# A change to a kernel

A Trainium2 kernel in Tile. Each change is traced through the code before it is run; then its result is given, and at the end why.

## The inputs

From the reference program:

~~~python
kernel_name = 'mk_decoder_postln_d2_seqx_r4_f333b7'
~~~

The reference program's inputs, by name, type and shape:

~~~text
x: float32 [4, 512, 512]
ctx_1024: float32 [4, 512, 256]
fside_BxSx2_0: float32 [4, 512, 2]
L0_attn_Wq: float32 [512, 512]
L0_attn_bq: float32 [512]
L0_attn_Wk: float32 [512, 512]
L0_attn_bk: float32 [512]
L0_attn_Wv: float32 [512, 512]
L0_attn_bv: float32 [512]
L0_attn_Wo: float32 [512, 512]
L0_attn_bo: float32 [512]
L0_xattn_Wq: float32 [128, 256]
L0_xattn_bq: float32 [128]
L0_xattn_Wk: float32 [128, 256]
L0_xattn_bk: float32 [128]
L0_ffn_down_w: float32 [512, 256]
L0_ffn_down_b: float32 [256]
L0_ffn_up_w: float32 [256, 512]
L0_ffn_up_b: float32 [512]
L0_ffn_router_w: float32 [512, 8]
L0_ffn_router_b: float32 [8]
L0_ffn_shared_w1: float32 [256, 256]
L0_ffn_shared_b1: float32 [256]
L0_ffn_shared_w2: float32 [256, 256]
L0_ffn_shared_b2: float32 [256]
L0_ffn_core_w: float32 [512, 512]
L0_ffn_core_b: float32 [512]
L0_ffn_e0_w1: float32 [256, 256]
L0_ffn_e0_b1: float32 [256]
L0_ffn_e0_w2: float32 [256, 256]
L0_ffn_e0_b2: float32 [256]
L0_ffn_e1_w1: float32 [256, 512]
L0_ffn_e1_b1: float32 [512]
L0_ffn_e1_w2: float32 [512, 256]
L0_ffn_e1_b2: float32 [256]
L0_ffn_e2_w1: float32 [256, 768]
L0_ffn_e2_b1: float32 [768]
L0_ffn_e2_w2: float32 [768, 256]
L0_ffn_e2_b2: float32 [256]
L0_ffn_e3_w1: float32 [256, 1024]
L0_ffn_e3_b1: float32 [1024]
L0_ffn_e3_w2: float32 [1024, 256]
L0_ffn_e3_b2: float32 [256]
L0_ffn_e4_w1: float32 [256, 256]
L0_ffn_e4_b1: float32 [256]
L0_ffn_e4_w2: float32 [256, 256]
L0_ffn_e4_b2: float32 [256]
L0_ffn_e5_w1: float32 [256, 512]
L0_ffn_e5_b1: float32 [512]
L0_ffn_e5_w2: float32 [512, 256]
L0_ffn_e5_b2: float32 [256]
L0_ffn_e6_w1: float32 [256, 768]
L0_ffn_e6_b1: float32 [768]
L0_ffn_e6_w2: float32 [768, 256]
L0_ffn_e6_b2: float32 [256]
L0_ffn_e7_w1: float32 [256, 1024]
L0_ffn_e7_b1: float32 [1024]
L0_ffn_e7_w2: float32 [1024, 256]
L0_ffn_e7_b2: float32 [256]
L1_attn_Wqkv: float32 [512, 3072]
L1_attn_Wo: float32 [2048, 512]
L1_xattn_Wq: float32 [512, 512]
L1_xattn_Wkv: float32 [256, 1024]
L1_xattn_Wout: float32 [512, 512]
L1_xattn_bout: float32 [512]
L1_ffn_w_gate: float32 [2048, 512]
L1_ffn_w_up: float32 [2048, 512]
L1_ffn_w_down: float32 [512, 2048]
~~~

## The kernel

This version passes the check below. Parts that the changes do not touch are left out, as marked.

~~~python
from contextlib import ExitStack
import numpy as np
import concourse.bass as bass
import concourse.tile as tile
from concourse import mybir
# ... lines 6 to 11 stand in the diff
PSUM = bass.MemoryType.PSUM
P = 128
B, S, F = 4, 512, 512
T = B * S
CTX = 256
L = 256
HID = [256, 512, 768, 1024, 256, 512, 768, 1024]
N_EXP = len(HID)
COST_LAMBDA = 1e-07
H1 = 16
D1 = 128
INNER = 2048
LN_EPS = 1e-05
Q_EPS = 1e-05
MASK_NEG = -2.3819763e38
ROUND = 12582912.0
TWO_PI_HI = 6.28125
TWO_PI_LO = float(np.float64(2 * np.pi) - 6.28125)
# ... lines 30 to 36 stand in the diff
R_BV, R_BO, R_CORE, R_UP, R_OUT = range(5)
def _constants():
    c = np.zeros((P, N_CONST), np.float32)
    r = np.arange(P)
    c[r, C_ID + r] = 1.0
    c[r ^ 1, C_PERM + r] = 1.0
    c[:, C_MASK:C_MASK + P] = np.where(r[None, :] > r[:, None], np.float32(MASK_NEG), np.float32(0.0))
    e = np.arange(N_EXP)
    c[:, C_LT:C_LT + 64] = (e[None, :] < e[:, None]).astype(np.float32).reshape(1, 64)
    c[:, C_COST:C_COST + 8] = np.float32(COST_LAMBDA) * np.array([2 * L * h for h in HID], np.float32)
    c[:, C_EVEN] = (r // 16) % 2 == 0
    c[:, C_ODD] = (r // 16) % 2 == 1
    c[:, C_ROW0] = r % 32 == 16
    c[:, C_ROW1] = r % 32 == 0
    c[:, C_SEL:C_SEL + P] = r[:, None] % 32 == r[None, :] % 16
    half = 4
    freqs = np.float32(10000.0) ** (-np.arange(half, dtype=np.float32) / np.float32(half))
    f = freqs[(r % 8) // 2]
    c[:, C_FC] = f
# ... lines 56 to 70 stand in the diff
    wp = ctx.enter_context(tc.tile_pool(name="weights", bufs=10))
    xp = ctx.enter_context(tc.tile_pool(name="resid", bufs=1))
    cp = ctx.enter_context(tc.tile_pool(name="const", bufs=1))
# ... lines 74 to 79 stand in the diff
        pools.clear()
        for name, (bufs, space) in space_of.items():
            kind = {"space": PSUM} if space else {}
            pools[name] = held.enter_context(tc.tile_pool(name=name, bufs=bufs, **kind))
    WIDE = {"pp": (1, False), "ps_s": (3, True), "ps_t": (2, True), "ps_m": (3, True)}
    ctx.callback(held.close)
    V, A, G, PE = nc.vector, nc.scalar, nc.gpsimd, nc.tensor
    def act(tag, free, bufs=1, dtype=F32):
        return ap.tile([P, *free], dtype, tag=tag, name=tag, bufs=bufs)
    def tmp(dtype=F32):
        return tp.tile([P, 512], dtype, tag="tmp", name="tmp")
    def small(n, tag, bufs=2):
        return sp.tile([P, n], F32, tag=tag, name=tag, bufs=bufs)
    def prob(tag, free, bufs, dtype=F32):
        return pools["pp"].tile([P, *free], dtype, tag=tag, name=tag, bufs=bufs)
    def pss():
        return pools["ps_s"].tile([P, 512], F32, tag="s", name="ps_s")
    def pst(dtype=F32):
        if "ps_t" not in pools:
            return psm(dtype)
        return pools["ps_t"].tile([P, 512], dtype, tag="t", name="ps_t")
    def psm(dtype=F32):
        return pools["ps_m"].tile([P, 512], dtype, tag="m", name="ps_m")
    def psb():
        return pools["ps_b"].tile([P, 2, 512], F32, tag="b", name="ps_b")
    def weight(free=(2048,), dtype=F32):
        return wp.tile([P, *free], dtype, tag="w", name="w")
    def load(src, free):
        w = weight(free)
        nc.sync.dma_start(w, src)
        return w
    def rows(w):
        return w.rearrange("(k p) n -> p k n", p=P)
    def tk(t):
        return slice(t * P, (t + 1) * P)
    def cols(b):
        return slice(b * S, (b + 1) * S)
    def mm(ps, lhs, rhs):
        n = len(lhs)
        for i, (x, y) in enumerate(zip(lhs, rhs)):
            PE.matmul(ps, lhsT=x, rhs=y, start=(i == 0), stop=(i == n - 1))
    kc = cp.tile([P, N_CONST], F32, tag="kc", name="kc")
    nc.sync.dma_start(kc, a["k_cols"])
    bc = cp.tile([P, N_COLS], F32, tag="bc", name="bc")
    nc.sync.dma_start(bc, a["b_cols"])
    pos_of = cp.tile([2 * B, P], F32, tag="pos_of", name="pos_of")
    nc.sync.dma_start(pos_of, a["k_pos"])
    ident = kc[:, C_ID:C_ID + P]
    perm = kc[:, C_PERM:C_PERM + P]
    causal_mask = kc[:, C_MASK:C_MASK + P]
    identb = cp.tile([P, P], BF16, tag="identb", name="identb")
    V.tensor_copy(identb, ident)
    ones = cp.tile([P, P], F32, tag="ones", name="ones")
    G.memset(ones, 1.0)
    def bias_row(i):
        t = ap.tile([P, 512], F32, tag="bias", name="bias", bufs=2)
        nc.sync.dma_start(t, a["b_rows"][i].partition_broadcast(P))
        return t
    def load_xt(b):
        xt = act("xT", [4, S])
        nc.sync.dma_start(xt, rows(a["xT"])[:, :, cols(b)])
        return xt
    xt0 = load_xt(0)
    w_q = load(rows(a["L0_attn_Wq"]), (4, F))
    w_k = load(rows(a["L0_attn_Wk"]), (4, F))
    w_v = load(rows(a["L0_attn_Wv"]), (4, F))
    bv = bias_row(R_BV)
    w_o = load(rows(a["L0_attn_Wo"]), (4, F))
    bo = bias_row(R_BO)
    X = []
    for t in range(T // P):
# ... lines 151 to 156 stand in the diff
    def layernorm(b):
        mv = small(8, "mv")
        for i in range(4):
            st = sp.tile([P, 6], F32, tag="bn", name="bn")
            V.bn_stats(st, X[4 * b + i])
            V.bn_aggr(mv[:, 2 * i:2 * i + 2], st)
        rstd = small(4, "rstd")
        A.activation(rstd, mv.rearrange("p (t s) -> p t s", s=2)[:, :, 1], AF.Sqrt, bias=LN_EPS)
        V.reciprocal(rstd, rstd)
        for i in range(4):
            x = X[4 * b + i]
            V.tensor_scalar(x, x, mv[:, 2 * i:2 * i + 1], rstd[:, i:i + 1], ALU.subtract, ALU.mult)
    def transposed(b):
        xt = act("xT", [4, S])
        for k in range(4):
            pt = pst()
            for t in range(4):
                PE.transpose(pt[:, tk(t)], X[4 * b + t][:, tk(k)], ident)
            if k % 2:
                V.tensor_copy(xt[:, k, :], pt)
            else:
                A.copy(xt[:, k, :], pt)
        return xt
    def softmax_scores(q, k, causal=False):
        ps, sums, nmax = [], small(4, "sums", 3), small(4, "nmax", 3)
# ... lines 182 to 193 left out
    def softmax_transposed(scored, causal=False):
        ps, sums = scored
# ... lines 196 to 200 left out
        for c in range(4):
            lo = c if causal else 0
            pt = pst()
# ... lines 204 to 212 left out
    def pipelined(heads, first, second):
        held = None
        for h in heads:
            got = first(h)
            if held is not None:
                second(*held)
            held = (h, got)
        second(*held)
    def add_projection(b, lhs, rhs):
        for t in range(4):
            ps = psm()
            mm(ps, [x[:, tk(t)] for x in lhs], rhs)
            V.tensor_tensor(X[4 * b + t], X[4 * b + t], ps, ALU.add)
    def chunks(w):
        return [w[:, k, :] for k in range(w.shape[1])]
    def l0_attn(xt0):
        open_pools({"pp": (1, False), "ps_s": (4, True), "ps_t": (2, True), "ps_m": (2, True)})
        scale = 1.0 / float(np.sqrt(8.0))
        pairs = [(b, m) for b in range(B) for m in range(4)]
        st, qk, acc, soft, turned = {"xt": xt0}, {}, {}, {}, {}
# ... lines 233 to 271 left out
        def normalise(n, qi):
            probs, sums, _ = soft[n]
# ... lines 274 to 277 left out
        def turn(n, qi, i):
            if (n, i) not in turned:
                turned[n, i] = prob(f"PT{i}", [4, S], 1)
            p, pt = soft[n][0][qi, i], pst()
            for c in range(4):
                PE.transpose(pt[:, tk(c)], p[:, tk(c)], ident)
            dst = turned[n, i][:, :, tk(qi)]
            src = pt.rearrange("p (c q) -> p c q", c=4)
            if i:
                A.copy(dst, src)
            else:
                V.tensor_copy(dst, src)
        def values(n):
# ... lines 291 to 294 left out
            for c in range(4):
                for i in range(2):
                    h = 2 * m + i
                    PE.matmul(av[half(i), :], lhsT=st["v"][:, c, 64 * h:64 * h + 64],
                              rhs=turned[n, i][:, c, :], start=(c == 0), stop=(c == 3))
            A.copy(st["ft"][:, m, :], av)
            del turned[n, 0], turned[n, 1], soft[n]
        N = len(pairs)
        for n in range(2):
            for step in range(4):
                project(n, step)
# ... lines 306 to 311 left out
        for n, (b, m) in enumerate(pairs):
            for step in range(4):
                turn(n, step, 0)
                if n + 1 < N:
                    scores(n + 1, step)
                turn(n, step, 1)
                if n + 2 < N:
                    project(n + 2, step)
                if n + 1 < N and step:
# ... lines 321 to 326 stand in the diff
            if m == 3:
                if b + 1 < B:
                    prep_values(b + 1)
                add_projection(b, chunks(st["ft"]), chunks(w_o))
                layernorm(b)
    l0_attn(xt0)
    open_pools(WIDE)
    def load_ctx(b):
        c = prob("ctx", [2, S], 1)
        nc.sync.dma_start(c, rows(a["ctxT"])[:, :, cols(b)])
        return c
    def l0_xattn(b):
        c = load_ctx(b)
        q, k = prob("q", [S], 3), prob("k", [S], 3)
        ps = psm()
        mm(ps, chunks(w_x0[:, 0]), chunks(c))
        V.tensor_scalar(q, ps, bc[:, B_XQ:B_XQ + 1], None, ALU.add)
        ps = psm()
        mm(ps, chunks(w_x0[:, 1]), chunks(c))
        A.activation(k, ps, AF.Identity, bias=bc[:, B_XK:B_XK + 1])
        scored = softmax_scores(q, k)
        xt = transposed(b)
# ... lines 349 to 362 left out
        pos = ap.tile([2 * B, S], F32, tag="bias", name="pos", bufs=2)
        for b in range(B):
            nc.sync.dma_start(pos[2 * b:2 * b + 2, :], a["posT"][:, cols(b)])
        ps = psm()
        PE.matmul(ps, lhsT=pos_of, rhs=pos, start=True, stop=True)
        sine(turns[0], ps, kc[:, C_FC:C_FC + 1], float(np.pi / 2))
        sine(turns[1], ps, kc[:, C_FS:C_FS + 1], 0.0)
    def load_ffn0():
        core = load(rows(a["L0_ffn_core_w"]), (4, F))
# ... lines 372 to 374 left out
        nc.sync.dma_start(down, rows(a["L0_ffn_down_w"]))
        nc.sync.dma_start(up, rows(a["L0_ffn_up_w"]))
        rw = cp.tile([P, 4, N_EXP], F32, tag="rw", name="rw")
        nc.sync.dma_start(rw, rows(a["L0_ffn_router_w"]))
        rb = cp.tile([P, N_EXP], F32, tag="rb", name="rb")
        nc.sync.dma_start(rb, a["L0_ffn_router_b"].partition_broadcast(P))
        return core, down, up, rw, rb
    def load_expert(e):
        name = f"L0_ffn_e{e}" if e < N_EXP else "L0_ffn_shared"
        hid = HID[e] if e < N_EXP else L
        n1, n2 = 2 * hid, hid // P * L
        if n1 + n2 <= 2048:
            w = weight()
            w1, w2 = w[:, :n1], w[:, n1:n1 + n2]
        else:
            w1, w2 = weight()[:, :n1], weight()[:, :n2]
        w1 = w1.rearrange("p (k n) -> p k n", k=2)
        w2 = w2.rearrange("p (k n) -> p k n", n=L)
        nc.sync.dma_start(w1, rows(a[name + "_w1"]))
        nc.sync.dma_start(w2, rows(a[name + "_w2"]))
        return w1, w2
    core_w, down_w, up_w, rw, rb = load_ffn0()
    order = [N_EXP, *range(N_EXP)]
# ... lines 398 to 552 stand in the diff
            V.scalar_tensor_tensor(y[0:64], ps[64:128], scale, sin[64:128], ALU.mult, ALU.mult)
            V.scalar_tensor_tensor(y[64:128], ps[0:64], scale, sin[0:64], ALU.mult, ALU.mult)
            G.tensor_tensor(dst, x, y, ALU.add)
        heads = [(b, h) for b in range(B) for h in range(H1)]
        st, qs, ks, ps_q, ps_sm = {}, {}, {}, {}, {}
        def prep_values(b):
            v = prob("v", [4, F], 1)
            for t in range(4):
                ps = psm()
                mm(ps, [st["xt"][:, k, tk(t)] for k in range(4)], chunks(wv))
                A.copy(v[:, t, :], ps)
            st["v"] = v
        def keys(n):
            b, h = heads[n]
            if h % 4 == 0:
                ps = psm()
                mm(ps, [wk[:, k, tk(h // 4)] for k in range(4)], chunks(st["xt"]))
                ks[b, h // 4] = prob("k", [S], 3)
                rope(ks[b, h // 4], ps, 1.0)
# ... lines 572 to 593 left out
        def normalise(n, qi):
            probs, sums, _ = ps_sm[n]
# ... lines 596 to 598 left out
        def turn(n, c):
            probs = ps_sm[n][0]
            pt = pst()
            for qi in range(c, 4):
                PE.transpose(pt[:, tk(qi)], probs[qi][:, tk(c)], ident)
            sb = prob("PT", [S], 6)
            if c % 2:
                V.tensor_copy(sb[:, c * P:], pt[:, c * P:])
            else:
                A.copy(sb[:, c * P:], pt[:, c * P:])
            return sb
# ... lines 610 to 633 left out
        for n, (b, h) in enumerate(heads):
# ... lines 635 to 637 left out
            for i in range(4):
                qi = 3 - i
                if n + 1 < N:
                    scores(n + 1, qi)
                if n + 2 < N:
                    queries(n + 2, i)
                pts.append(turn(n, i))
                if n + 1 < N and i:
                    normalise(n + 1, qi + 1)
            values(n, pts)
            if n + 1 < N:
# ... lines 649 to 654 stand in the diff
                layernorm(b)
                if b + 1 < B:
                    prep_values(b + 1)
    quant = {}
    EARLY, MIDDLE, LATE = range(3)
    def quantized(plan, name, n, sums_at, rounds_at):
        src = rows(a[name])
        per = 2048 // n
        got = {}
        def chunk(c):
            got["w"] = load(src[:, per * c:per * (c + 1), :], (per, n))
        def half(w, i):
            return w.rearrange("p k n -> p (k n)")[:, 1024 * i:1024 * i + 1024]
        def add_up(c, i):
            if c == 0 and i == 0:
                got["part"] = small(8, "part", 1)
            V.tensor_reduce(got["part"][:, 2 * c + i:2 * c + i + 1], half(got["w"], i), AX.X, ALU.add,
                            apply_absolute_value=True)
        def scale_of():
            row = small(1, "one", 8)
            V.tensor_reduce(row, got["part"], AX.X, ALU.add)
            ps = pst()
            PE.matmul(ps[:, :1], lhsT=ones, rhs=row, start=True, stop=True)
            scale = cp.tile([P, 1], F32, tag=f"ws_{name}", name="ws")
            V.tensor_scalar(scale, ps[:, :1], 1.0 / (F * INNER), Q_EPS, ALU.mult, ALU.add)
            got["inv"] = cp.tile([P, 1], F32, tag=f"wi_{name}", name="wi")
            V.reciprocal(got["inv"], scale)
            wq = got["wq"] = [weight((2 * per, n), BF16) for _ in range(2)]
# ... lines 683 to 695 left out
    def l1_xattn():
        even, odd = kc[:, C_EVEN:C_EVEN + 1], kc[:, C_ODD:C_ODD + 1]
        mask = (even, odd)
        one_row = (kc[:, C_ROW0:C_ROW0 + 1], kc[:, C_ROW1:C_ROW1 + 1])
        st, qk, pts, avs, kept, vv, maxes = {}, {}, {}, {}, {}, [], []
        def strip(i):
            return slice(32 * i, 32 * i + 32)
        def load_batch(b):
            own = weight((4, S))
# ... lines 705 to 713 left out
        def turn_residual(b, k):
            if k == 0:
                st["xt"] = act("xT", [4, S])
            pt = psm()
# ... lines 718 to 739 left out
        def rotate(what):
            cos, sin = st["rope"]
# ... lines 742 to 758 left out
        def row_maxes(g, qi, half, s):
            at = maxes[g % 2][:, qi, :].rearrange("p (i c) -> p i c", c=32)
            V.tensor_reduce(at[:, 2 * half:2 * half + 2, 16 * (1 - g % 2)], s, AX.X, ALU.max, negate=True)
        def turn_maxes(g):
            pt, q = psm(), qk["q", g]
# ... lines 764 to 792 left out
        def invert_sums():
            pt = psm()
# ... lines 795 to 797 left out
            of = pt.rearrange("p (q i u c) -> p q i u c", q=4, u=2, c=16)
# ... lines 799 to 855 left out
        for name, n, steps in (("L1_ffn_gateT", INNER, (2, 19)), ("L1_ffn_upT", INNER, (35, 52)),
                               ("L1_ffn_downT", F, (68, 110))):
            quantized(plan, name, n, *steps)
        def begin(i):
# ... lines 860 to 874 left out
        def run():
# ... lines 876 to 883 left out
            N = 32 * B
            for step in range(min(x for x, _ in todo), max(x for x, _ in todo) + 1):
                ahead, now, past = step + 5, step, step - 1
                for half in range(2):
                    if 0 <= ahead < N:
                        s1 = psb()
                        first_pass(ahead // 4, ahead % 4, half, s1)
                    if 0 <= now < N:
                        s2 = psb()
                        second_pass(now // 4, now % 4, 1 - half, s2)
                    if 0 <= ahead < N:
                        row_maxes(ahead // 4, ahead % 4, half, s1)
                    if 0 <= now < N:
                        exponentials(now // 4, now % 4, 1 - half, s2)
                    if half == 0:
                        for f, args in todo.get((step, EARLY), ()):
                            f(*args)
                        if 0 <= past < N:
                            values(past // 4, past % 4)
                        for f, args in todo.get((step, MIDDLE), ()):
                            f(*args)
                for f, args in todo.get((step, LATE), ()):
# ... lines 906 to 912 stand in the diff
        wg, sg = quant["L1_ffn_gateT"]
        wu, su = quant["L1_ffn_upT"]
        wd, sd = quant["L1_ffn_downT"]
        def quantize(x, scratch, xq, s):
            V.tensor_reduce(s, x, AX.X, ALU.max, apply_absolute_value=True)
            V.tensor_scalar(s, s, 1.0 / 127.0, Q_EPS, ALU.mult, ALU.add)
            inv = small(1, "one", 8)
            V.reciprocal(inv, s)
            V.tensor_scalar(scratch, x, inv, ROUND, ALU.mult, ALU.add)
            A.activation(xq, scratch, AF.Copy, bias=-ROUND)
        def flipped(dst, src, n):
            for c in range(n // 4):
                pt = pst(BF16)
                for i in range(4):
                    PE.transpose(pt[:, tk(i)], src[:, tk(4 * c + i)], identb)
                V.tensor_copy(dst[:, 4 * c:4 * c + 4, :], pt.rearrange("p (k n) -> p k n", k=4))
        def first(t):
            s = small(1, "one", 8)
            xq, xqt = tmp(BF16), prob("q", [4, P], 3, BF16)
            quantize(X[t], tmp(), xq, s)
            flipped(xqt, xq, 4)
            gs, us = small(1, "one", 8), small(1, "one", 8)
            V.tensor_tensor(gs, s, sg, ALU.mult)
            V.tensor_tensor(us, s, su, ALU.mult)
            h = [prob("P", [512], 8) for _ in range(4)]
            for n in range(4):
                pg, pu = pss(), psm()
                nn = slice(512 * n, 512 * n + 512)
                mm(pg, chunks(xqt), [w[:, nn] for w in wg])
                mm(pu, chunks(xqt), [w[:, nn] for w in wu])
                g = tmp()
                A.activation(g, pg, AF.Silu, scale=gs)
                V.scalar_tensor_tensor(h[n], pu, us, g, ALU.mult, ALU.mult)
            return h
        def second(t, h):
            part, s, inv = small(4, "part4"), small(1, "one", 8), small(1, "one", 8)
            for n in range(4):
                V.tensor_reduce(part[:, n:n + 1], h[n], AX.X, ALU.max, apply_absolute_value=True)
            V.tensor_reduce(s, part, AX.X, ALU.max)
            V.tensor_scalar(s, s, 1.0 / 127.0, Q_EPS, ALU.mult, ALU.add)
            V.reciprocal(inv, s)
            hq = prob("v", [4, 512], 1, BF16)
            for n in range(4):
                V.tensor_scalar(h[n], h[n], inv, ROUND, ALU.mult, ALU.add)
                A.activation(hq[:, n, :], h[n], AF.Copy, bias=-ROUND)
            hqt = act("attnT", [16, P], dtype=BF16)
            flipped(hqt, hq.rearrange("p n c -> p (n c)"), 16)
            po = psm()
            mm(po, chunks(hqt), wd)
            ds = small(1, "one", 8)
            V.tensor_tensor(ds, s, sd, ALU.mult)
            V.scalar_tensor_tensor(X[t], po, ds, X[t], ALU.mult, ALU.add)
            if t % 4 == 3:
                layernorm(t // 4)
                for i in range(4):
                    nc.sync.dma_start(out[tk(t - 3 + i), :], X[t - 3 + i])
        pipelined(range(T // P), first, second)
    l1_ffn()
def _layout(inp):
    f = {k: np.asarray(v) for k, v in inp.items()}
    d = {"x": f["x"].reshape(T, F)}
    d["xT"] = d["x"].T
    d["ctxT"] = f["ctx_1024"].reshape(T, CTX).T
    d["posT"] = f["fside_BxSx2_0"].reshape(T, 2).T
    for n in ("Wq", "Wk", "Wv", "Wo"):
        d[f"L0_attn_{n}"] = f[f"L0_attn_{n}"]
    d["L0_xattn_WqT"], d["L0_xattn_WkT"] = f["L0_xattn_Wq"].T, f["L0_xattn_Wk"].T
    for n in ("down_w", "up_w", "router_w", "router_b", "shared_w1", "shared_w2", "core_w"):
        d[f"L0_ffn_{n}"] = f[f"L0_ffn_{n}"]
    for e in range(N_EXP):
        for n in ("w1", "w2"):
            d[f"L0_ffn_e{e}_{n}"] = f[f"L0_ffn_e{e}_{n}"]
    for n in ("L1_attn_Wqkv", "L1_attn_Wo", "L1_xattn_Wq", "L1_xattn_Wkv", "L1_xattn_Wout"):
        d[n] = f[n]
    for n in ("gate", "up", "down"):
        d[f"L1_ffn_{n}T"] = f[f"L1_ffn_w_{n}"].T
    along = [f["L0_attn_bq"], f["L0_attn_bk"], f["L0_xattn_bq"], f["L0_xattn_bk"], f["L0_ffn_down_b"]]
    along += [f[f"L0_ffn_e{e}_b1"] for e in range(N_EXP)] + [f["L0_ffn_shared_b1"]]
# ... lines 991 to 996 stand in the diff
def build(arrays):
    import concourse.bacc as bacc
    nc = bacc.Bacc("TRN2", target_bir_lowering=False, num_devices=1)
    args = {k: nc.dram_tensor(f"in_{k}", v.shape, mybir.dt.from_np(v.dtype), kind="ExternalInput").ap()
            for k, v in arrays.items()}
    out = nc.dram_tensor("out_0", (T, F), F32, kind="ExternalOutput").ap()
    with tile.TileContext(nc) as tc:
        decoder_kernel(tc, args, out)
    return nc
def kernel(**inputs):
# ... lines 1007 to 1010 left out
    return r.results[0]["out_0"].reshape(B, S, F)
~~~

## The check

Each version is built for the chip and then run in the instruction-level simulator with its race detector on. The run must end, and the outputs must be finite and agree with the reference within bounds. A version can fail by a data race, a semaphore race, a deadlock, NaN or inf, wrong values, a read of memory that it has not written, or a refusal by the build. The simulator fills memory that was never written with NaN and refuses most reads of bytes that still belong to an earlier tile. Tile gives a tile its slot at its first write; tiles of one tag take their slots in the order in which the code first writes them, while other ready work may be reordered; a deadlock over slots is found when the kernel is built. The race detector takes semaphore waits and drains, with what follows from them, as order. Queue order serves between TensorE's matmuls and transposes, except in the row-tile case below; on another engine it does not order a compute instruction's write after an earlier compute instruction's read, whatever the distance. It also counts as data races, when nothing orders them, two engines on one PSUM bank and 32-partition quadrant, reads included; two matmuls from different row tiles of one tiling mode into one bank and quadrant; and two Pool instructions in which different Q7 cores both read or both write the same 16 partitions, the cores being counted from each operand's start partition. A wait on an engine's compute instruction covers its earlier compute instructions. Most reads of SBUF or PSUM bytes last written under another tensor's name are refused, padding included.

## Change 1, to the kernel above

~~~diff
--- before.py
+++ after.py
@@ -6,6 +6,7 @@
 from concourse._compat import with_exitstack
 F32 = mybir.dt.float32
 BF16 = mybir.dt.bfloat16
+I32 = mybir.dt.int32
 AF = mybir.ActivationFunctionType
 ALU = mybir.AluOpType
 AX = mybir.AxisListType
@@ -30,7 +31,9 @@
 PI_IN = 3.1415925
 C_ID, C_PERM, C_MASK, C_LT, C_COST, C_EVEN, C_ODD, C_FC, C_FS, C_B2W, C_ROW0, C_ROW1, C_SEL = (
     0, 128, 256, 384, 448, 456, 457, 458, 459, 460, 461, 462, 463)
-N_CONST = 591
+C_BELOW, C_BASE = 591, 719
+N_CONST = 727
+ROOM, BLOCK, MORE = T, 512, 384
 B_Q, B_K, B_XQ, B_XK, B_DOWN, B_E1 = 0, 4, 8, 9, 10, 12
 N_HCH = sum(HID) // P
 N_COLS = B_E1 + N_HCH + L // P
@@ -56,15 +59,15 @@
     c[:, C_FS] = np.where(r % 2 == 0, -f, f)
     c[:N_EXP, C_B2W] = 1.0
     c[N_EXP, C_B2W] = 0.1
-    sel8 = np.zeros((N_EXP, N_EXP, P), np.float32)
-    sel8[e, e, :] = 1.0
+    c[:, C_BELOW:C_BELOW + P] = r[:, None] < r[None, :]
+    c[:, C_BASE:C_BASE + N_EXP] = e * ROOM
     pos_of = np.zeros((2 * B, P), np.float32)
     pos_of[2 * (r // 32) + (r % 16) // 8, r] = 1.0
     fr = np.float32(1.0) / np.float32(10000.0) ** (np.arange(0, D1, 2, dtype=np.float32) / np.float32(D1))
     ang = np.arange(S, dtype=np.float32)[None, :] * fr[:, None]
     cos, sin = np.cos(ang), np.sin(ang)
     rope = np.stack([np.concatenate([cos, cos]), np.concatenate([sin, -sin])]).astype(np.float32)
-    return {"k_cols": c, "k_sel8": sel8.reshape(N_EXP, N_EXP * P), "k_pos": pos_of, "k_rope": rope}
+    return {"k_cols": c, "k_pos": pos_of, "k_rope": rope}
 @with_exitstack
 def decoder_kernel(ctx: ExitStack, tc: tile.TileContext, a: dict, out: bass.AP):
     nc = tc.nc
@@ -74,6 +77,7 @@
     ap = ctx.enter_context(tc.tile_pool(name="act", bufs=1))
     tp = ctx.enter_context(tc.tile_pool(name="tmp", bufs=4))
     sp = ctx.enter_context(tc.tile_pool(name="small", bufs=2))
+    dp = ctx.enter_context(tc.tile_pool(name="lists", bufs=1, space=bass.MemoryType.DRAM))
     pools, held = {}, ExitStack()
     def open_pools(space_of):
         held.close()
@@ -151,6 +155,14 @@
         x = xp.tile([P, F], F32, tag=f"x{t}", name=f"x{t}")
         nc.sync.dma_start(x, a["x"][tk(t), :])
         X.append(x)
+    hidden_of = dp.tile([N_EXP * ROOM, L], F32, tag="hidden", name="hidden")
+    result_of = dp.tile([N_EXP * ROOM, L], F32, tag="result", name="result")
+    zeros = weight()
+    G.memset(zeros, 0.0)
+    def clear(i):
+        per = N_EXP * ROOM // 16
+        for x in (hidden_of, result_of):
+            nc.sync.dma_start(x[i * per:(i + 1) * per, :].rearrange("(p r) n -> p (r n)", p=P), zeros)
     w_x0 = weight((2, 2, P))
     nc.sync.dma_start(w_x0[:, 0], rows(a["L0_xattn_WqT"]))
     nc.sync.dma_start(w_x0[:, 1], rows(a["L0_xattn_WkT"]))
@@ -321,6 +333,7 @@
                     normalise(n + 1, step - 1)
             if m == 1 and b + 1 < B:
                 st["xt"] = load_xt(b + 1)
+            clear(n)
             values(n)
             if n + 1 < N:
                 normalise(n + 1, 3)
@@ -398,155 +411,302 @@
     experts = {e: load_expert(e) for e in order[:2]}
     for b in range(B):
         l0_xattn(b)
-    def gates(b, xt, gt):
+    def l0_ffn():
+        slots = [cp.tile([P, T // P], I32, tag=f"slot{k}", name="slot") for k in range(2)]
+        share = [cp.tile([P, T // P], F32, tag=f"share{k}", name="share") for k in range(2)]
+        run = cp.tile([P, N_EXP], F32, tag="run", name="run")
+        counts = cp.tile([P, 12], I32, tag="counts", name="counts")
+        cub, ub = bias_row(R_CORE), bias_row(R_UP)
+        b_down = prob("ctx", [2, S], 1).rearrange("p k n -> p (k n)")[:, :L]
+        nc.sync.dma_start(b_down, a["b_down"].partition_broadcast(P))
+        G.tensor_tensor(cub, cub, ub, ALU.add)
+        G.memset(run, 0.0)
+        b1g = cp.tile([P, N_HCH], F32, tag="b1g", name="b1g")
+        A.activation(b1g, bc[:, B_E1:B_E1 + N_HCH], AF.Gelu)
+        gh, shared = [weight(), weight()], [weight(), weight()]
+        base = {e: B_E1 + sum(HID[:e]) // P for e in range(N_EXP + 1)}
+        st, rt, scatters, now = {}, {}, [], {}
         def t48(m):
             return sp.tile([P, 4, N_EXP], F32, tag=f"t48_{m}", name="t48", bufs=1)
         def along(x):
             return x.unsqueeze(2).to_broadcast([P, 4, N_EXP])
-        ps = psm()
-        lg = t48(0)
-        for t in range(4):
-            mm(ps[:, 8 * t:8 * t + 8], [xt[:, k, tk(t)] for k in range(4)], chunks(rw))
-        V.tensor_tensor(lg, ps[:, :32].rearrange("p (t e) -> p t e", t=4),
-                        rb.unsqueeze(1).to_broadcast([P, 4, N_EXP]), ALU.add)
-        V.tensor_tensor(lg, lg, kc[:, C_COST:C_COST + 8].unsqueeze(1).to_broadcast([P, 4, N_EXP]),
-                        ALU.subtract)
-        mx, sm = small(4, "mx", 1), small(4, "sm", 1)
-        V.tensor_reduce(mx, lg, AX.X, ALU.max)
-        V.tensor_tensor(lg, lg, along(mx), ALU.subtract)
-        A.activation(lg, lg, AF.Exp)
-        V.tensor_reduce(sm, lg, AX.X, ALU.add)
-        V.reciprocal(sm, sm)
-        p = t48(1)
-        V.tensor_tensor(p, lg, along(sm), ALU.mult)
-        above, ties = (tmp()[:, :256].rearrange("p (t e j) -> p t e j", t=4, e=8) for _ in range(2))
-        pj = p.unsqueeze(2).to_broadcast([P, 4, 8, 8])
-        pe = p.unsqueeze(3).to_broadcast([P, 4, 8, 8])
-        lower = kc[:, C_LT:C_LT + 64].rearrange("p (e j) -> p e j", e=8)
-        V.tensor_tensor(ties, pj, pe, ALU.is_equal)
-        V.tensor_tensor(ties, ties, lower.unsqueeze(1).to_broadcast([P, 4, 8, 8]), ALU.mult)
-        V.tensor_tensor(above, pj, pe, ALU.is_gt)
-        V.tensor_tensor(above, above, ties, ALU.add)
-        rank, first, second = t48(2), t48(3), t48(4)
-        V.tensor_reduce(rank, above, AX.X, ALU.add)
-        V.tensor_scalar(first, rank, 0.0, None, ALU.is_equal)
-        V.tensor_scalar(second, rank, 1.0, None, ALU.is_equal)
-        p1, p2 = small(4, "p1", 1), small(4, "p2", 1)
-        V.tensor_tensor(lg, first, p, ALU.mult)
-        V.tensor_reduce(p1, lg, AX.X, ALU.add)
-        V.tensor_tensor(lg, second, p, ALU.mult)
-        V.tensor_reduce(p2, lg, AX.X, ALU.add)
-        e2, g1 = small(4, "e2", 1), small(4, "g1", 1)
-        V.tensor_tensor(e2, p2, p1, ALU.subtract)
-        A.activation(e2, e2, AF.Exp)
-        V.tensor_scalar(g1, e2, 1.0, None, ALU.add)
-        V.reciprocal(g1, g1)
-        V.tensor_tensor(e2, e2, g1, ALU.mult)
-        V.tensor_tensor(first, first, along(g1), ALU.mult)
-        V.tensor_tensor(second, second, along(e2), ALU.mult)
-        V.tensor_tensor(first, first, second, ALU.add)
-        pt = pst()
-        for t in range(4):
-            PE.transpose(pt[:N_EXP, tk(t)], first[:, t, :], ident)
-        V.tensor_copy(gt[:, cols(b)], pt[:N_EXP, :])
-    def l0_ffn():
-        cub, ub = bias_row(R_CORE), bias_row(R_UP)
-        G.tensor_tensor(cub, cub, ub, ALU.add)
-        b1g = cp.tile([P, N_HCH], F32, tag="b1g", name="b1g")
-        A.activation(b1g, bc[:, B_E1:B_E1 + N_HCH], AF.Gelu)
-        gh = [weight(), weight()]
-        acc = [weight(), weight()]
-        gt = pools["pp"].tile([N_EXP, T], F32, tag="v", name="gt", bufs=1)
-        for b in range(B):
-            xt = transposed(b)
+        def rows_of(i):
+            return gh[i // 8][:, L * (i % 8):L * (i % 8) + L]
+        def hidden(b):
+            xt = st["xt"] = transposed(b)
+            for t in (0, 2):
+                ps = psm()
+                for u in range(2):
+                    mm(ps[:, L * u:L * u + L], [xt[:, k, tk(t + u)] for k in range(4)], chunks(down_w))
+                i = 4 * b + t
+                g = gh[i // 8][:, L * (i % 8):L * (i % 8) + 2 * L]
+                V.tensor_tensor(g.rearrange("p (u n) -> p u n", u=2), ps.rearrange("p (u n) -> p u n", u=2),
+                                b_down.unsqueeze(1).to_broadcast([P, 2, L]), ALU.add)
+                A.activation(g, g, AF.Gelu)
+            gx = st["gx", b] = prob("v", [4, S], 1) if b == 2 else act("attnT", [4, S])
+            A.activation(gx, xt, AF.Gelu)
+        def logits(b):
+            ps, lg, xt = psm(), t48(0), st["xt"]
+            for t in range(4):
+                mm(ps[:, 8 * t:8 * t + 8], [xt[:, k, tk(t)] for k in range(4)], chunks(rw))
+            V.tensor_tensor(lg, ps[:, :32].rearrange("p (t e) -> p t e", t=4),
+                            rb.unsqueeze(1).to_broadcast([P, 4, N_EXP]), ALU.add)
+            V.tensor_tensor(lg, lg, kc[:, C_COST:C_COST + 8].unsqueeze(1).to_broadcast([P, 4, N_EXP]),
+                            ALU.subtract)
+            mx, sm = small(4, "mx", 1), small(4, "sm", 1)
+            V.tensor_reduce(mx, lg, AX.X, ALU.max)
+            V.tensor_tensor(lg, lg, along(mx), ALU.subtract)
+            A.activation(lg, lg, AF.Exp)
+            V.tensor_reduce(sm, lg, AX.X, ALU.add)
+            V.reciprocal(sm, sm)
+            p = t48(1)
+            V.tensor_tensor(p, lg, along(sm), ALU.mult)
+            above, ties = (tmp()[:, :256].rearrange("p (t e j) -> p t e j", t=4, e=8) for _ in range(2))
+            pj = p.unsqueeze(2).to_broadcast([P, 4, 8, 8])
+            pe = p.unsqueeze(3).to_broadcast([P, 4, 8, 8])
+            lower = kc[:, C_LT:C_LT + 64].rearrange("p (e j) -> p e j", e=8)
+            V.tensor_tensor(ties, pj, pe, ALU.is_equal)
+            V.tensor_tensor(ties, ties, lower.unsqueeze(1).to_broadcast([P, 4, 8, 8]), ALU.mult)
+            V.tensor_tensor(above, pj, pe, ALU.is_gt)
+            V.tensor_tensor(above, above, ties, ALU.add)
+            rank, first, second = t48(2), t48(3), t48(4)
+            V.tensor_reduce(rank, above, AX.X, ALU.add)
+            V.tensor_scalar(first, rank, 0.0, None, ALU.is_equal)
+            V.tensor_scalar(second, rank, 1.0, None, ALU.is_equal)
+            both, before = t48(5), t48(6)
+            V.tensor_tensor(both, first, second, ALU.add)
+            V.tensor_copy(before[:, 0, :], run)
+            for t in range(3):
+                V.tensor_tensor(before[:, t + 1, :], before[:, t, :], both[:, t, :], ALU.add)
+            V.tensor_tensor(run, before[:, 3, :], both[:, 3, :], ALU.add)
+            rt[b] = first, second, both, before
+            p1, p2 = small(4, "p1", 1), small(4, "p2", 1)
+            V.tensor_tensor(lg, first, p, ALU.mult)
+            V.tensor_reduce(p1, lg, AX.X, ALU.add)
+            V.tensor_tensor(lg, second, p, ALU.mult)
+            V.tensor_reduce(p2, lg, AX.X, ALU.add)
+            g1, e2 = (x[:, 4 * b:4 * b + 4] for x in share)
+            V.tensor_tensor(e2, p2, p1, ALU.subtract)
+            A.activation(e2, e2, AF.Exp)
+            V.tensor_scalar(g1, e2, 1.0, None, ALU.add)
+            V.reciprocal(g1, g1)
+            V.tensor_tensor(e2, e2, g1, ALU.mult)
+        def send(b):
+            first, second, both, before = rt.pop(b)
+            ps, place = pst(), t48(0)
+            flat = [x.rearrange("p t e -> p (t e)") for x in (both, before)]
+            mm(ps[:, :32], [kc[:, C_BELOW:C_BELOW + P], ones], flat)
+            V.tensor_tensor(place, ps[:, :32].rearrange("p (t e) -> p t e", t=4),
+                            kc[:, C_BASE:C_BASE + 8].unsqueeze(1).to_broadcast([P, 4, N_EXP]), ALU.add)
+            for mask, slot in zip((first, second), slots):
+                at = small(4, "at")
+                V.tensor_tensor(mask, mask, place, ALU.mult)
+                V.tensor_reduce(at, mask, AX.X, ALU.add)
+                V.tensor_copy(slot[:, 4 * b:4 * b + 4], at)
+            for i in range(4 * b, 4 * b + 4):
+                for slot in slots:
+                    s = G.indirect_dma_start(out=hidden_of[:], out_offset=bass.IndirectOffsetOnAxis(
+                        ap=slot[:, i:i + 1], axis=0), in_=rows_of(i), in_offset=None).ins
+                    for other in scatters:
+                        tc.declare_no_dep(s, other, reason="every token has rows of its own")
+                    scatters.append(s)
+            if b == B - 1:
+                ps = pst()
+                PE.matmul(ps[:, :N_EXP], lhsT=ones, rhs=run, start=True, stop=True)
+                each = counts.rearrange("p (n c) -> p n c", c=3)
+                pairs = ps[:, :N_EXP].rearrange("p (n c) -> p n c", c=2)
+                most = small(4, "most", 1)
+                V.tensor_reduce(most, pairs, AX.X, ALU.max)
+                V.tensor_copy(each[:, :, 0], most)
+                V.tensor_copy(each[:, :, 1:3], pairs)
+        def core(b):
+            add_projection(b, chunks(st.pop(("gx", b))), chunks(core_w))
+        def products(e, n, x, col, sink):
+            w1, w2 = experts[e]
+            nj = w2.shape[1]
+            def first(j):
+                c = base[e] + j
+                ps = psm()
+                mm(ps[:, :n], [w1[:, k, tk(j)] for k in range(2)], x)
+                h, hg = prob("q", [S], 3), prob("k", [S], 3)
+                A.activation(h[:, :n], ps[:, :n], AF.Gelu, bias=bc[:, c:c + 1])
+                if e < N_EXP:
+                    V.tensor_scalar(hg[:, :n], h[:, :n], b1g[:, c - B_E1:c - B_E1 + 1], None, ALU.subtract)
+                else:
+                    V.tensor_scalar(hg, h, 0.1, None, ALU.mult)
+                return hg
+            def second(j, hg):
+                if j == 0:
+                    now["o"] = [pss(), pss()]
+                if e < N_EXP:
+                    for t in range(n // P):
+                        last = t % 2 == 1 or t == n // P - 1
+                        PE.matmul(now["o"][t // 2][:, L * (t % 2):L * (t % 2) + L], lhsT=hg[:, tk(t)],
+                                  rhs=w2[:, j, :], start=(j == 0 and t % 2 == 0), stop=(j == nj - 1 and last))
+                else:
+                    for m in range(2):
+                        PE.matmul(now["o"][m], lhsT=w2[:, j, tk(m)], rhs=hg, start=(j == 0), stop=(j == nj - 1))
+                if j == nj - 1:
+                    sink(now["o"])
+            return [(lambda j=j: first(j), lambda hg, j=j: second(j, hg)) for j in range(nj)]
+        def run_pieces(pieces, between=()):
+            held, between = None, dict(between)
+            for i, (first, second) in enumerate(pieces):
+                got = first()
+                if i in between:
+                    between[i]()
+                if held:
+                    held[0](held[1])
+                held = second, got
+            held[0](held[1])
+        def shared_expert(b):
+            x = [prob("PT", [S], 6) for _ in range(2)]
             for m in range(2):
-                ps = psm()
-                mm(ps, [down_w[:, k, tk(m)] for k in range(4)], chunks(xt))
-                A.activation(gh[m][:, cols(b)], ps, AF.Gelu, bias=bc[:, B_DOWN + m:B_DOWN + m + 1])
-            gates(b, xt, gt)
-            gx = act("attnT", [4, S])
-            A.activation(gx, xt, AF.Gelu)
-            for t in range(4):
-                G.tensor_tensor(X[4 * b + t], X[4 * b + t], cub, ALU.add)
-            add_projection(b, chunks(gx), chunks(core_w))
-        sel8 = ap.tile([N_EXP, N_EXP, P], F32, tag="attnT", name="sel8")
-        nc.sync.dma_start(sel8, a["k_sel8"].rearrange("k (e p) -> k e p", e=N_EXP))
+                pt = pst()
+                for t in range(4):
+                    PE.transpose(pt[:, tk(t)], rows_of(4 * b + t)[:, tk(m)], ident)
+                V.tensor_copy(x[m], pt)
+            def sink(o):
+                A.copy(shared[0][:, cols(b)], o[0])
+                V.tensor_copy(shared[1][:, cols(b)], o[1])
+            run_pieces(products(N_EXP, S, x, None, sink))
+        def fetch(e, start, n, got=None):
+            got = got if got is not None else prob("ctx", [n // P, L], 1)
+            at = e * ROOM + start
+            d = nc.sync.dma_start(got, hidden_of[at:at + n, :].rearrange("(u p) n -> p u n", p=P)).ins
+            for s in scatters:
+                tc.add_manual_dep(d, s.name, mybir.DependencyInfo(
+                    mybir.DependencyClass.Sync, mybir.DependencyReason.DATA), reason="rows of the list")
+            return got
+        def turn(got, n, x=None):
+            x = x or [prob("PT", [S], 6) for _ in range(2)]
+            for m in range(2):
+                pt = pst()
+                for t in range(n // P):
+                    PE.transpose(pt[:, tk(t)], got[:, t, tk(m)], ident)
+                if m:
+                    V.tensor_copy(x[m][:, :n], pt[:, :n])
+                else:
+                    A.copy(x[m][:, :n], pt[:, :n])
+            return x
+        def store(e, start, n):
+            def sink(o):
+                for i in range((n // P + 1) // 2):
+                    u = min(2, n // P - 2 * i)
+                    r, w = prob("P", [S], 8), L * u
+                    if i:
+                        V.tensor_copy(r[:, :w], o[i][:, :w])
+                    else:
+                        A.copy(r[:, :w], o[i][:, :w])
+                    at = e * ROOM + start + 2 * i * P
+                    nc.sync.dma_start(result_of[at:at + u * P, :].rearrange("(u p) n -> p u n", p=P),
+                                      r[:, :w].rearrange("p (u n) -> p u n", u=u))
+            return sink
+        def block(e, start, n, x, between=()):
+            run_pieces(products(e, n, [y[:, :n] for y in x], None, store(e, start, n)), between)
+        def add_every(e):
+            w2 = experts[e][1]
+            ps, at = pst(), base[e] - B_E1
+            mm(ps[:1, :L], [b1g[:, at + i:at + i + 1] for i in range(w2.shape[1])], chunks(w2))
+            V.tensor_tensor(every, every, ps[:1, :L], ALU.add)
+        hidden(0)
+        logits(0)
+        core(0)
+        hidden(1)
+        send(0)
+        logits(1)
+        shared_expert(0)
+        hidden(2)
+        send(1)
+        logits(2)
+        core(1)
+        shared_expert(1)
+        hidden(3)
+        send(2)
+        logits(3)
         b2 = ap.tile([N_EXP + 1, L], F32, tag="bias", name="b2", bufs=2)
         nc.sync.dma_start(b2, a["b2_rows"])
-        every = pools["pp"].tile([1, L], F32, tag="every", name="every", bufs=1)
+        every = prob("cos", [S], 1)[:1, :L]
         ps = pst()
         PE.matmul(ps[:1, :L], lhsT=kc[:N_EXP + 1, C_B2W:C_B2W + 1], rhs=b2, start=True, stop=True)
         V.tensor_copy(every, ps[:1, :L])
-        steps = [(n, e, b, j) for n, e in enumerate(order) for b in range(B)
-                 for j in range((HID[e] if e < N_EXP else L) // P)]
-        base = {e: B_E1 + sum(HID[:e]) // P for e in range(N_EXP + 1)}
-        now = {}
-        def first(step):
-            n, e, b, j = step
-            if b == 0 and j == 0 and n + 1 < len(order) and order[n + 1] not in experts:
-                experts[order[n + 1]] = load_expert(order[n + 1])
-            w1, w2 = experts[e]
-            nj = w2.shape[1]
-            if e < N_EXP and b == 0 and j == 0:
-                ps = pst()
-                mm(ps[:1, :L], [b1g[:, base[e] - B_E1 + i:base[e] - B_E1 + i + 1] for i in range(nj)],
-                   chunks(w2))
-                V.tensor_tensor(every, every, ps[:1, :L], ALU.add)
-            if e < N_EXP and j == 0:
-                ps = pst()
-                PE.matmul(ps, lhsT=sel8[:, e, :], rhs=gt[:, cols(b)], start=True, stop=True)
-                now["g"] = tmp()
-                A.copy(now["g"], ps)
-            ps = psm()
-            mm(ps, [w1[:, k, tk(j)] for k in range(2)], [g[:, cols(b)] for g in gh])
-            h = prob("q", [S], 3)
-            c = base[e] + j
-            A.activation(h, ps, AF.Gelu, bias=bc[:, c:c + 1])
-            hg = prob("k", [S], 3)
-            if e < N_EXP:
-                V.scalar_tensor_tensor(hg, h, b1g[:, c - B_E1:c - B_E1 + 1], now["g"],
-                                       ALU.subtract, ALU.mult)
-            else:
-                V.tensor_scalar(hg, h, 0.1, None, ALU.mult)
-            return hg
-        def second(step, hg):
-            n, e, b, j = step
-            _, w2 = experts[e]
-            nj = w2.shape[1]
-            if j == 0:
-                now["o"] = [pss(), pss()]
-            for m in range(2):
-                PE.matmul(now["o"][m], lhsT=w2[:, j, tk(m)], rhs=hg, start=(j == 0), stop=(j == nj - 1))
-            if j == nj - 1:
-                for m in range(2):
-                    o = acc[m][:, cols(b)]
-                    if n == 0:
-                        V.tensor_copy(o, now["o"][m])
-                    else:
-                        V.tensor_tensor(o, o, now["o"][m], ALU.add)
+        shared_expert(2)
+        send(3)
         all_angles()
-        pipelined(steps, first, second)
+        experts.update((e, load_expert(e)) for e in range(1, 4))
+        shared_expert(3)
+        add_every(0)
+        add_every(1)
+        def add_bias():
+            for x in X:
+                G.tensor_tensor(x, x, cub, ALU.add)
+        turned = {0: turn(fetch(0, 0, BLOCK), BLOCK)}
+        add_bias()
+        for e in range(N_EXP):
+            ahead = {}
+            if e + 1 < N_EXP:
+                got = fetch(e + 1, 0, BLOCK)
+                ahead[1] = lambda: turned.update({e + 1: turn(got, BLOCK)})
+            block(e, 0, BLOCK, turned.pop(e), ahead)
+            if 0 < e < N_EXP - 1:
+                add_every(e + 1)
+            if e % 2 == 0:
+                continue
+            got = act("xT", [2, MORE // P, L])
+            more = [fetch(e - 1 + i, BLOCK, MORE, got[:, i]) for i in range(2)]
+            most, *count = nc.values_load_multi_w_load_instructions(counts[0:1, 3 * (e // 2):3 * (e // 2) + 3])[1]
+            with tc.If(most > BLOCK):
+                for i in range(2):
+                    with tc.If(count[i] > BLOCK):
+                        x = turn(more[i], MORE)
+                        block(e - 1 + i, BLOCK, MORE, x)
+                        with tc.If(count[i] > BLOCK + MORE):
+                            for start in range(BLOCK + MORE, ROOM, MORE):
+                                n = min(MORE, ROOM - start)
+                                block(e - 1 + i, start, n, turn(fetch(e - 1 + i, start, n), n, x))
+            experts.update((i, load_expert(i)) for i in range(e + 3, min(e + 5, N_EXP)))
         everyT = cp.tile([P, 2], F32, tag="everyT", name="everyT")
         for m in range(2):
             ps = pst()
             PE.matmul(ps[:, :1], lhsT=every[:, tk(m)], rhs=ones[:1, :1], start=True, stop=True)
             V.tensor_copy(everyT[:, m:m + 1], ps[:, :1])
+        results = {}
         for b in range(B):
-            o = act("xT", [2, S])
+            y = results[b] = weight((4, 2, L))
+            for t in range(4):
+                for k in range(2):
+                    G.indirect_dma_start(out=y[:, t, k, :], out_offset=None, in_=result_of[:],
+                                         in_offset=bass.IndirectOffsetOnAxis(
+                                             ap=slots[k][:, 4 * b + t:4 * b + t + 1], axis=0))
+        core(2)
+        core(3)
+        def finish(b):
+            y, o = results.pop(b), prob("ctx", [2, S], 1)
+            for t in range(4):
+                g1, g2 = (x[:, 4 * b + t:4 * b + t + 1] for x in share)
+                A.activation(y[:, t, 0, :], y[:, t, 0, :], AF.Copy, scale=g1)
+                V.scalar_tensor_tensor(y[:, t, 0, :], y[:, t, 1, :], g2, y[:, t, 0, :], ALU.mult, ALU.add)
             for m in range(2):
-                V.tensor_scalar(o[:, m, :], acc[m][:, cols(b)], everyT[:, m:m + 1], None, ALU.add)
+                pt = pst()
+                for t in range(4):
+                    PE.transpose(pt[:, tk(t)], y[:, t, 0, tk(m)], ident)
+                V.scalar_tensor_tensor(o[:, m, :], pt, everyT[:, m:m + 1], shared[m][:, cols(b)],
+                                       ALU.add, ALU.add)
             add_projection(b, chunks(o), chunks(up_w))
             layernorm(b)
-    l0_ffn()
-    def l1_attn(at_end):
+        return finish
+    finish = l0_ffn()
+    def l1_attn(at_start, at_end):
+        cos, sin = prob("cos", [S], 1), prob("sin", [S], 1)
+        nc.sync.dma_start(cos, a["k_rope"][0])
+        nc.sync.dma_start(sin, a["k_rope"][1])
         wqkv = rows(a["L1_attn_Wqkv"])
         wk = load(wqkv[:, :, 4 * F:5 * F], (4, F))
         wv = load(wqkv[:, :, 5 * F:6 * F], (4, F))
-        wq = [load(wqkv[:, :, g * F:(g + 1) * F], (4, F)) for g in range(4)]
-        wo = [load(rows(a["L1_attn_Wo"])[:, 4 * g:4 * g + 4, :], (4, F)) for g in range(4)]
-        cos, sin = prob("cos", [S], 1), prob("sin", [S], 1)
-        nc.sync.dma_start(cos, a["k_rope"][0])
-        nc.sync.dma_start(sin, a["k_rope"][1])
+        wq, wo = [None] * 4, [None] * 4
+        for of, g in ((wq, 0), (wq, 1), (wo, 0), (wq, 2), (wo, 1), (wq, 3), (wo, 2), (wo, 3)):
+            src = wqkv[:, :, g * F:(g + 1) * F] if of is wq else rows(a["L1_attn_Wo"])[:, 4 * g:4 * g + 4, :]
+            of[g] = load(src, (4, F))
         def rope(dst, ps, scale):
             x, y = tmp(), tmp()
             V.scalar_tensor_tensor(x, ps, scale, cos, ALU.mult, ALU.mult)
@@ -649,6 +809,8 @@
                 normalise(n + 1, 0)
             if h == 13 and b + 1 < B:
                 st["xt"] = transposed(b + 1)
+            if n < 3:
+                at_start(n)
             if n >= N - 5:
                 at_end(n - N + 5)
             if h == 15:
@@ -906,7 +1068,8 @@
                     f(*args)
         return begin, run
     begin, run = l1_xattn()
-    l1_attn(begin)
+    finish(0)
+    l1_attn(lambda n: finish(n + 1), begin)
     run()
     open_pools(WIDE)
     def l1_ffn():
@@ -991,6 +1154,7 @@
     d["b_cols"] = np.concatenate(along).reshape(N_COLS, P).T
     d["b_rows"] = np.stack([f[n] for n in ("L0_attn_bv", "L0_attn_bo", "L0_ffn_core_b", "L0_ffn_up_b",
                                            "L1_xattn_bout")])
+    d["b_down"] = f["L0_ffn_down_b"]
     d["b2_rows"] = np.stack([f[f"L0_ffn_e{e}_b2"] for e in range(N_EXP)] + [f["L0_ffn_shared_b2"]])
     d.update(_constants())
     return {k: np.ascontiguousarray(v) for k, v in d.items()}
~~~

### Trace

1. Hunks in order.
- `I32`; constants `C_BELOW` (591..718), `C_BASE` (719..726), `N_CONST` 727; `ROOM`=2048, `BLOCK`=512, `MORE`=384; `sel8` removed.
- DRAM pool `lists`: `hidden_of`, `result_of`, each [16384, 256] fp32; `zeros` in tag `w`; `clear(n)` in the `l0_attn` loop.
- `l0_ffn` rewritten: routing slots, indirect scatter and gather, nested `tc.If`; tags `w`, `attnT`, `v`, `ctx`, `PT`, `P`, `q`, `k`, `cos`, `xT`, `bias`; PSUM `s`, `t`, `m`.
- `l1_attn`: reordered loads, `at_start(n)` runs `finish(n+1)`.
- `_layout` gains `b_down`.

2. `clear`. `per` = 1024 rows = 8 rows × 256 per partition = 2048 elements, the width of `zeros`. `pairs` has 16 entries, so rows 0..16383 of both lists are zeroed before any scatter, fetch or gather. No unwritten DRAM is read.

3. Tag `w` (10 slots) up to the first If. During attention: w_q, w_k, w_v, w_o, zeros, w_x0 = 6. On entering `l0_ffn`: core, down, up (allocation lines left out; two or three tiles), shared expert 1 tile (512+512 ≤ 2048), expert 0 one tile, gh 2, shared 2: 8 or 9.
- down is last read in `hidden(3)`, gh and the shared expert in `shared_expert(3)`.
- Experts 1, 2, 3: n1+n2 = 2048 (1 tile), 3072 (2), 4096 (2). The loads into these five tiles are written before `shared_expert(3)`; those without a slot wait for it, and it needs nothing from them.
- Afterwards: core, up, shared 2, e0 1, e1 1, e2 2, e3 2 = 10 at most. It fits.

4. Tag `w` later. After If(e=1) e0 and e1 free two slots, e4 and e5 take two. After If(e=3) four are free, e6 and e7 take four; total core, up, shared 2, e4, e5, 4 = 10. After If(e=7) the four `y` tiles fit: 8 live. `core(2)`, `core(3)` free core, `finish(0)` frees y0: up, shared 2, y1..y3 = 6.
- wk, wv, wq0, wq1 make 10. wo0, wq2, wo1 take y1..y3 after `finish(1..3)` at n = 0, 1, 2. wq3, wo2, wo3 take up and the two shared tiles after `finish(3)`.
- Do heads 0..2 need a waiting tile? `queries` and the `wo` use are in left-out lines; the load order puts wq0, wq1 among the four that fit. `add_projection` and `layernorm` in `finish` request no `w` tile. No cycle shows.

5. Single-slot tags.
- `attnT`: gx0 is read by `core(0)` before `hidden(1)`; gx1 by `core(1)` before `hidden(3)`; gx2 goes to `v`, which is why `hidden(2)` ahead of `core(1)` does not block. gx3 and gx2 live until `core(2)`, `core(3)`; neither tag is requested in between in the printed lines (the start of `all_angles` is left out).
- `ctx`: `b_down` ends at `hidden(3)`; `fetch(e+1)` waits for `turn(e)`, which is earlier in the code.
- `cos`: `every` ends at the `everyT` matmuls, before the rope load.
- `bias` (2 slots): cub, ub; ub ends at the first add; b2 takes it and ends at its matmul; `pos` follows; cub stays to `add_bias`. Two suffice.
- `t48_0`: `lg` of b ends in `logits(b)`, `place` in `send(b)`, before `logits(b+1)`.

6. Slot indices. The first matmul gives the count of partitions p < q with `both` set (`C_BELOW[p,q]` = p<q); the second sums `before` over all partitions, which is the number of earlier tokens of that expert. Adding e·2048 gives unique rows, at most 2047 within an expert since a token picks an expert once. The Trainium skill, "DMA: Bandwidth & Descriptors", requires unique destination indices in one scatter; this holds, and it also makes `declare_no_dep` true. `counts` holds [max, count 2n, count 2n+1] at 3n, matching `3 * (e // 2)`.

7. Order on DRAM. Each scatter writes `hidden_of[:]` after the clears; only scatter-to-scatter edges are removed, so each keeps its edge to the clears. Every `fetch` gets a Sync edge to all 32 scatters; the first fetch is written after `send(3)`. For the fetch inside the innermost If, the scatters lie outside the block; the builder's handling is not printed, and the scatters are complete through the earlier fetches. Stores hit disjoint rows; gathers read `result_of[:]` and follow all of them as tracked reads.

8. PSUM groups in `second`. Bank o[0] holds t=0 in columns 0..255 and t=1 in 256..511. `start` is set only for j=0, t even. The Trainium skill, "PSUM — Partial Sum Buffer", gives this idiom: one first matmul clears the bank's bits, and the second group on disjoint columns overwrites, then adds. n=512: both banks full. n=384: t=2 alone in o[1], `store` copies u=1, w=256, only written columns. n=128 (start 1664+384=2048 ends the range: starts 896, 1280, 1664, all n=384) never occurs. In `hidden`, the two groups per bank are complete one after the other; clearing bits leaves the data. ACT and DVE copy from different banks.

9. Tiles across If. `turned[e+1]` holds two `PT` slots through the If; inside, `turn` takes two more of six, and the innermost loop reuses `x`. `ctx` is free at the If because `ahead[1]` runs at i=1, which exists for every e (nj ≥ 2); the lambda runs within its own trip. `more` in `xT` is [2,3,256], within the slot, and written before the If. `now["o"]` takes 2 of 3 `s` banks; sinks of the previous block release them. Skipped Ifs leave zero rows that no slot addresses.

10. Values. Expert rows: gelu(h) − b1g times w2, scaled by g1, e2 in `finish`, plus `everyT` and `shared`, as before. `add_every` runs for 0, 1, then 2..7: each once, while the weights are live (e4 is loaded after If(e=1), used at e=3). The new hidden is token-major with `b_down` along the free axis, the same value.
- `add_bias` must follow all reads of X by `transposed(b)`: it comes after `hidden(3)`. `gx` is taken from `xt`, so delaying `core(2)`, `core(3)` changes nothing. `finish(b+1)` at n=b precedes `transposed(b+1)` at h=13.

11. Legality and space. GpSimd touches only SBUF; indirect DMAs are on GpSimd; fp32-to-int32 copies go to SBUF. `every` and `ps[:1]` start at partition 0. New SBUF is under 1 KiB; the `every` tag is removed, `k_sel8` gone. `P`, `PT`, `cos` bufs agree with later printed uses; the earlier uses of `P` and `PT` are left out.

12. Weighing. No fault follows from the printed lines. The riskiest access is `fetch` reading `hidden_of` after 32 mutually unordered scatters, closed by `tc.add_manual_dep(d, s.name, ...Sync...)`; next is the exact fill of ten `w` slots, and the builder's treatment of nested Ifs. The forecast is a pass.

Verdict before the run: it passes the check (chance of passing: 62 in 100).

### Result

The version passed the check.

## Why change 1 passed

A near version produced NaN or inf:

~~~text
NonfiniteError: hidden_3073 has 12288 nan elements, 9.375%
~~~

From that version to this one (the hunks that bear on the fault; 3 others are left out):

~~~diff
--- before.py
+++ after.py
@@ -156,4 +156,12 @@
         nc.sync.dma_start(x, a["x"][tk(t), :])
         X.append(x)
+    hidden_of = dp.tile([N_EXP * ROOM, L], F32, tag="hidden", name="hidden")
+    result_of = dp.tile([N_EXP * ROOM, L], F32, tag="result", name="result")
+    zeros = weight()
+    G.memset(zeros, 0.0)
+    def clear(i):
+        per = N_EXP * ROOM // 16
+        for x in (hidden_of, result_of):
+            nc.sync.dma_start(x[i * per:(i + 1) * per, :].rearrange("(p r) n -> p (r n)", p=P), zeros)
     w_x0 = weight((2, 2, P))
     nc.sync.dma_start(w_x0[:, 0], rows(a["L0_xattn_WqT"]))
@@ -326,4 +334,5 @@
             if m == 1 and b + 1 < B:
                 st["xt"] = load_xt(b + 1)
+            clear(n)
             values(n)
             if n + 1 < N:
@@ -404,6 +413,4 @@
         l0_xattn(b)
     def l0_ffn():
-        hidden_of = dp.tile([N_EXP * ROOM, L], F32, tag="hidden", name="hidden")
-        result_of = dp.tile([N_EXP * ROOM, L], F32, tag="result", name="result")
         slots = [cp.tile([P, T // P], I32, tag=f"slot{k}", name="slot") for k in range(2)]
         share = [cp.tile([P, T // P], F32, tag=f"share{k}", name="share") for k in range(2)]
~~~

The easiest place to break is `fetch`. It reads a fixed `BLOCK` of 512 rows of `hidden_of` per expert, and in the version above `MORE` = 384 further rows ahead of the `If`, while the scatters in `send` write only as many rows as tokens were routed there. The rest needs another writer, and `clear(n)` is that writer. It runs on all 16 trips over `pairs`, each copying `zeros` onto `N_EXP * ROOM // 16` = 1024 rows, so all 16384 rows of `hidden_of` and `result_of` are written before routing.

The near version had neither `zeros` nor `clear`. Its message reports 12288 NaN elements as 9.375%. That makes the region 131072 elements, or 512 × 256, the size of one `BLOCK` fetch. 12288 / 256 = 48 rows, likely the unfilled tail of a list of 464 tokens. The message names `hidden` but not the expert or the instruction.

The deciding rule comes from the check and the message, not from a skill page: unwritten memory holds NaN, and here the NaN in the rows of `hidden` that a `BLOCK` fetch reads fails the run. Whether `result_of` needs the clear as well is not run. No slot addresses the tail rows; whether stale bytes there would harm a chip run is also not run.

The trace in hindsight. The forecast was right. Step 2 decided it: 16 trips × 1024 rows cover both lists. Step 12 ranked the scatter-to-fetch order first, while the near run points at the unfilled rows.

Step 11 is false in "New SBUF is under 1 KiB". The additions are `kc` 544, `slot` 128, `share` 128, `run` 32, `counts` 48, two `t48` tags 256, `at` 32 and `most` 16, which total 1184 bytes per partition before padding and removals. The build still fit.

Steps 3, 4, 5, 7 and 11 rested partly on left-out lines or unprinted builder behaviour. The pass settles the ten `w` slots and the build of the nested Ifs. It does not show that the innermost If executed.

To carry over. When a change reads fixed-size blocks from a DRAM list that an indirect scatter fills only up to a data-dependent count, find the writer of the rows past the count and multiply out its trips to confirm that it covers every row a block can read.
